# A change to a kernel

A Trainium2 kernel in raw Bass. Each change is traced through the code before it is run; then its result is given, and at the end why.

## The inputs

The reference program's inputs, by name, type and shape:

~~~text
x: float32 [6250, 256]
src: int32 [100000]
dst: int32 [100000]
edge_attr_4: float32 [100000, 4]
edge_attr_8: float32 [100000, 8]
node_vec1: float32 [6250, 1]
L0_gnn_W_gc: float32 [256, 256]
L0_gnn_b_gc: float32 [256]
L0_gnn_W_res: float32 [256, 256]
L0_gnn_b_res: float32 [256]
L0_gnn_Wg: float32 [256, 64]
L0_gnn_bg: float32 [64]
L0_gnn_w1: float32 [64, 256, 512]
L0_gnn_b1: float32 [64, 512]
L0_gnn_w2: float32 [64, 512, 256]
L0_gnn_b2: float32 [64, 256]
L0_gnn_gamma: float32 [256]
L0_gnn_beta: float32 [256]
L1_gnn_w_neigh: float32 [256, 256]
L1_gnn_w_self: float32 [256, 256]
L1_gnn_b_self: float32 [256]
L2_gnn_W_conv: float32 [256, 128]
L2_gnn_b_conv: float32 [128]
L2_gnn_W_lin: float32 [128, 256]
L2_gnn_b_lin: float32 [256]
L3_gnn_sc_w0: float32 [64, 64]
L3_gnn_sc_w1: float32 [64, 64]
L3_gnn_lin1_w0: float32 [64, 64]
L3_gnn_lin1_w1: float32 [64, 64]
L3_gnn_fc_w1: float32 [8, 64]
L3_gnn_fc_w2: float32 [64, 256]
L3_gnn_lin2_w00: float32 [64, 64]
L3_gnn_lin2_w01: float32 [64, 64]
L3_gnn_lin2_w10: float32 [64, 64]
L3_gnn_lin2_w11: float32 [64, 64]
~~~

## The kernel

This version passes the check below. Parts that the changes do not touch are left out, as marked.

~~~python
from contextlib import ExitStack
import numpy as np
import concourse.bass as bass
from concourse import mybir
F32 = mybir.dt.float32
I32 = mybir.dt.int32
U32 = mybir.dt.uint32
BF16 = mybir.dt.bfloat16
ALU = mybir.AluOpType
ACT = mybir.ActivationFunctionType
AX_X = mybir.AxisListType.X
ds = bass.ds
N = 6250
E = 100000
D = 256
P = 125
T = N // P
Q = 128
WIN = 128
# ... lines 20 to 27 stand in the diff
X_EXP = 64
HID = 512
CAP = 1024
# ... lines 31 to 40 stand in the diff
    def __call__(self, ins):
        self.n += 1
        ins.then_inc(self.sem, 1)
        self.eng.wait_ge(self.sem, self.base + self.n)
def for_tiles(eng, count, body, ahead=(), ring=2, turns=False):
# ... lines 46 to 65 left out
def staggered(count, *steps):
    most = max(lead for lead, _ in steps)
    for at in range(-most, count):
        for lead, f in steps:
            if 0 <= at + lead < count:
                f(at + lead)
def load_values(eng, row, most):
    return eng.bass.values_load_multi_w_load_instructions(
        row, engines=[eng.engine], min_val=0, max_val=most,
        skip_runtime_bounds_check_because="the table of windows is clamped to these bounds where it is written")[1]
def is_zero(turn):
    return isinstance(turn, int) and turn == 0
def carry_wait(eng, sem):
    eng.sem_inc(sem, 1)
def dram(nc, name, shape, dt=F32):
    return nc.dram_tensor(name, shape, dt, kind="Internal").ap()
def bc(ap, axis, shape):
    return ap.unsqueeze(axis).broadcast_to(shape)
class Net:
    def __init__(self, nc, ctx, a):
        self.nc, self.a = nc, a
        def sb(name, shape, dt=F32):
            return ctx.enter_context(nc.sbuf_tensor(name, shape, dt))
        self.x = sb("x_res", [P, T, D])
        self.acc_full = sb("acc", [Q, T * 2 * D])
        self.acc = self.acc_full[0:P, :]
        self.src_w = sb("src_w", [Q, WINDOWS], I32)
        self.dst_w = sb("dst_w", [Q, WINDOWS])
        self.win_tab = sb("win_tab", [1, 2 * WINDOWS], I32)
        self.ident = sb("ident", [Q, Q])
        self.iota_i = sb("iota_i", [Q, MT])
        self.first_edge = sb("first_edge", [WG, GROUPS_W], I32)
        self.base_col = sb("base_col", [WG, GROUPS_W])
        self.below = sb("below", [P, T])
        self.flag = sb("flag", [1, 1], I32)
        self.edges = dram(nc, "edges", [EPAD, 2], I32)
# ... lines 102 to 108 stand in the diff
        self.deg_in = sb("deg_in", [P, T])
        self.ra = sb("ra", [P, T])
        self.rb = sb("rb", [P, T])
# ... lines 112 to 119 left out
        self.bank = [ctx.enter_context(nc.psum_tensor(f"bank{i}", [Q, 512], F32)) for i in range(8)]
# ... lines 121 to 125 left out
class Phase:
    def __init__(self, net, name):
        self.net, self.nc, self.name = net, net.nc, name
# ... lines 129 to 137 left out
    def sb(self, name, shape, dt=F32):
        return self.ctx.enter_context(self.nc.sbuf_tensor(f"{self.name}_{name}", shape, dt))
    def sem(self, name):
        sem = self.nc.alloc_semaphore(f"{self.name}_{name}")
        self.net.used.append(sem)
        return sem
# ... lines 144 to 152 left out
def split_parts(step, dve, parts, whole):
    for k in range(3):
        step(dve.tensor_copy(parts[k], whole))
        if k < 2:
            step(dve.tensor_tensor(whole, whole, parts[k], ALU.subtract))
# ... lines 158 to 169 left out
def prepare(net, buf):
    a = net.a
    COLS = 8
    with net.phase("prep") as ph:
# ... lines 174 to 176 left out
        tiles, lanes = base[:, 3 * EC:4 * EC], base[:, 4 * EC:5 * EC]
        whole = base[:, 5 * EC:6 * EC].bitcast(I32)
# ... lines 179 to 192 left out
        below, count = net.below, ph.sb("count", [P, T])
# ... lines 194 to 202 left out
        s_step, s_hot, s_used, s_hist = ph.sem("step"), ph.sem("hot"), ph.sem("used"), ph.sem("hist")
        s_below, s_cnt, s_pairs, s_end = ph.sem("below"), ph.sem("cnt"), ph.sem("pairs"), ph.sem("end")
        s_edge = ph.sem("edge")
        s_past, s_sum, s_copies, s_zero = ph.sem("past"), ph.sem("sum"), ph.sem("copies"), ph.sem("zero")
# ... lines 207 to 209 left out
        with ph.block() as block:
# ... lines 211 to 227 left out
            def _(sp):
# ... lines 229 to 232 left out
                sp.dma_start(next_dst[P - 1:P, 0:EC - 1], dst[tail + 1:E].unsqueeze(0)).then_inc(s_ids[1], 16)
                sp.dma_start(next_dst[P - 1:P, EC - 1:EC], dst[E - 1:E].unsqueeze(0)).then_inc(s_ids[1], 16)
                sp.dma_start(ids[0], a["src"].rearrange("(p c) -> p c", c=EC)).then_inc(s_ids[0], 16)
# ... lines 236 to 243 left out
                    sp.dma_start(net.b2_parts[k], b2_parts[k][:, :]).then_inc(s_clear, 16)
                sp.wait_ge(s_clear, 16 * (MT // CLEAR) + 48)
                sp.wait_ge(s_x, 16)
# ... lines 247 to 253 stand in the diff
                              a["edge_scal_t"].rearrange("k (r n) -> (k r) n", r=32)).then_inc(s_copies, 16)
                act.wait_ge(s_copies, 48)
            @block.vector
            def _(dve):
                step = Chain(dve, s_step)
                dve.memset(zero_bf[:, :], 0.0).then_inc(s_zero, 1)
                dve.wait_ge(s_const, 7)
                dve.tensor_copy(iota_bf[:, :], net.iota_i[0:P, 0:P])
# ... lines 262 to 347 left out
    tiles, lanes = base[:, 2 * EC:3 * EC], base[:, 3 * EC:4 * EC]
    whole, place = base[:, 4 * EC:5 * EC].bitcast(I32), base[:, 5 * EC:6 * EC]
# ... lines 350 to 355 left out
        count, offset, junk = ph.sb("count", [P, T]), ph.sb("offset", [P, T]), ph.sb("junk", [P, T])
        to = [ph.sb(f"to{b}", [P, 1], I32) for b in (0, 1)]
        rec = [(ph.sb(f"ids{b}", [P, 2], I32), ph.sb(f"attr{b}", [P, 4]), ph.sb(f"scal{b}", [P, 8])) for b in (0, 1)]
        rows = [ph.sb(f"rows{b}", [P, 8]) for b in (0, 1)]
# ... lines 360 to 362 left out
        s_idle, s_grouped, s_rows = ph.sem("idle"), ph.sem("grouped"), [ph.sem("rows0"), ph.sem("rows1")]
# ... lines 364 to 386 left out
                    def stage(t, b, first):
                        if not first:
                            dve.wait_ge(s_sent[b], (t - b) * 24)
                        dve.tensor_copy(to[b][:, :], place[:, ds(t, 1)]).then_inc(s_to, 1)
# ... lines 391 to 414 left out
                    def load(t, b, first):
                        if not first:
                            sp.wait_ge(s_sent[b], (t - b) * 24)
                        for r, of in zip(rec[b], sources):
                            sp.dma_start(r[:, :], of[:, ds(t, 1), :].rearrange("p c k -> p (c k)")).then_inc(s_rec[b], 16)
# ... lines 420 to 444 left out
                    def store(t, b, first):
                        act.wait_ge(s_flat, t + 1)
                        act.dma_start(net.scal_t[:, ds(P * t, P)], cols[b][:, :]).then_inc(s_stored[b], 16)
# ... lines 448 to 450 left out
def load_windows(net):
    with net.phase("windows") as ph:
        got = [ph.sb(f"got{g}", [WG, 2 * WIN], I32) for g in range(GROUPS_W)]
        src = [ph.sb(f"src{g}", [WG, WIN]) for g in range(GROUPS_W)]
# ... lines 455 to 457 left out
        with ph.block() as block:
# ... lines 459 to 477 left out
            def _(pe):
                for g in range(GROUPS_W):
                    pe.wait_ge(s_flat, 2 * g + 2)
                    k, c = divmod(g, GROUPS_W // 2)
                    for of, to in ((src[g], of_src[k]), (dst[g], of_dst[k])):
                        pe.transpose(to[:, WG * c:WG * (c + 1)], of[:, :], net.ident[0:WG, 0:WG]).then_inc(s_turned, 1)
def node_row(view, t):
    return view[:, ds(t, 1), :].rearrange("p a d -> p (a d)")
STORE = 5
# ... lines 487 to 493 stand in the diff
    PER = WPI // GROUPS
    AHEAD = 12
    HOTS, HOT_AHEAD = 8, 6
    BANKS = 4
    with net.phase(tag) as ph:
        msg = [ph.sb(f"msg{r}", [Q, sums]) for r in range(WPI)]
        hot = [ph.sb(f"hot{r}", [Q, HOT_W]) for r in range(HOTS)]
        idx = [ph.sb(f"idx{g}", [Q, PER], I32) for g in range(GROUPS)]
        s_idx, s_idle = ph.sem("idx"), ph.sem("idle")
        s_msg = [ph.sem(f"msg{r}") for r in range(WPI)]
        s_hot, s_sum, s_add = ph.sem("hot"), ph.sem("sum"), ph.sem("add")
        s_ones, s_const, s_root, s_rooted = ph.sem("ones"), ph.sem("const"), ph.sem("root"), ph.sem("rooted")
        side = net.bank[BANKS]
        if root:
            weights, biases, to_x = root
            root_w, root_b = ph.sb("root_w", [Q, 2, D]), ph.sb("root_b", [len(biases), D])
        if shift:
            conv_b, lin_w, lin_b = shift
# ... lines 512 to 523 stand in the diff
        with ph.block() as block:
            @block.gpsimd
            def _(pool):
                if degrees:
                    for r in range(WPI):
                        pool.memset(msg[r][:, D:sums], 1.0).then_inc(s_ones, 1)
                def body(i, tile, last):
                    for g in range(GROUPS):
                        pool.wait_ge(s_idx, GROUPS * i + g + 1)
                        carry_wait(pool, s_idle)
                        for r in range(PER):
                            pool.indirect_dma_start(
                                out=msg[PER * g + r][:, 0:D], out_offset=None, in_=table[:, :],
                                in_offset=bass.IndirectOffsetOnAxis(ap=idx[g][:, r:r + 1], axis=0),
# ... lines 538 to 540 left out
            def _(dve):
                def stage(i, r):
                    if r % PER == 0:
                        dve.wait_ge(s_sum, WPI * i + r + PER)
                        dve.tensor_copy(idx[r // PER][:, :].bitcast(F32),
                                        net.src_w[:, ds(WPI * i + r, PER)].bitcast(F32)).then_inc(s_idx, 1)
                def match(i, r):
                    dve.tensor_scalar(hot[r % HOTS][:, :], net.iota_i[:, 0:HOT_W], net.dst_w[:, ds(WPI * i + r, 1)], None,
                                      ALU.is_equal).then_inc(s_hot, 1)
                def add(i, w, tile):
                    dve.wait_ge(s_sum, WPI * i + w + 1 + WPI)
                    dve.wait_ge(s_add, WPI * i + w + BANKS)
                    row, bank = node_row(acc, tile), net.bank[w % BANKS]
                    if degrees:
# ... lines 555 to 571 stand in the diff
                        add(i, w, tiles[w])
                        if w + AHEAD < WPI:
                            stage(i, w + AHEAD)
                        elif not last:
                            stage(i + 1, w + AHEAD - WPI)
                        if w + HOT_AHEAD < WPI:
# ... lines 578 to 590 stand in the diff
                    stage(0, r)
# ... lines 592 to 597 stand in the diff
                if shift:
                    dve.wait_ge(s_ones, 16 * loads)
                    dve.tensor_scalar(shift_cols[:, :], net.ones[:, 0:P], shift_c[:, :], None, ALU.mult).then_inc(s_const, 1)
                    dve.wait_ge(s_root, 1)
                iterations(dve, body)
            @block.tensor
            def _(pe):
                pe.sem_inc(s_sum, WPI)
                if degrees:
                    pe.wait_ge(s_ones, WPI + 16 * loads)
                else:
                    pe.wait_ge(s_ones, 16 * loads)
                if shift:
# ... lines 611 to 624 stand in the diff
                                pe.matmul(side[0:P, 0:D], node_cols(net, i)[:, c * P:(c + 1) * P], root_w[:, c, :],
                                          start=(c == 0), stop=False)
                            pe.matmul(side[0:P, 0:D], net.ones[0:len(biases), 0:P], root_b[:, :],
                                      start=False, stop=True).then_inc(s_root, 1)
# ... lines 629 to 646 stand in the diff
                    sp.dma_start(root_w[:, :, :], in_chunks(weights)).then_inc(s_ones, 16)
                    for k, b in enumerate(biases):
                        sp.dma_start(root_b[k:k + 1, :], b.unsqueeze(0)).then_inc(s_ones, 16)
                if shift:
# ... lines 651 to 662 stand in the diff
def node_root(net, t):
    return node_row(net.acc[:, T * D:2 * T * D].rearrange("p (t d) -> p t d", d=D), t)
def table_stage(net, tag, table, load, stage, products, scale, make_w=None, by=None, keep=True, clear=None,
                clear_sums=False, init=False, after=None):
    RING = 2 * STORE
    with net.phase(tag) as ph:
        rows = [ph.sb(f"rows{b}", [P, D]) for b in range(STORE)]
        ring = [ph.sb(f"cols{b}", [Q, 2 * P]) for b in range(STORE if not keep else 0)]
        out = [ph.sb(f"out{b}", [P, STORE, D]) for b in (0, 1)]
        stats, mv, nothing = ph.sb("stats", [P, RING, 6]), ph.sb("mv", [P, RING, 2]), ph.sb("nothing", [P, D])
        turned, product, made, beside = net.bank[0:2], net.bank[2:4], net.bank[4], net.bank[5:7]
        s_w, s_made, s_w_ready = ph.sem("w"), ph.sem("made"), ph.sem("w_ready")
        s_updated, s_stat, s_aggr, s_root, s_recip, s_norm = (ph.sem("updated"), ph.sem("stat"), ph.sem("aggr"), ph.sem("root"),
# ... lines 676 to 680 left out
        acc = net.acc_view(D)
# ... lines 682 to 752 left out
                def body(t):
                    pe.wait_ge(s_copied, t + 1)
                    if t >= 2:
                        pe.wait_ge(s_emitted, t - 1)
                        if after:
                            pe.wait_ge(s_after, t - 1)
                    products(pe, cols(t), product[t % 2], beside[t % 2]).then_inc(s_product, 1)
# ... lines 760 to 785 left out
                def add(t):
                    dve.wait_ge(s_product, t + 1)
                    after(dve, t, beside[t % 2]).then_inc(s_after, 1)
# ... lines 789 to 794 left out
def node_stage(net, tag, chunks, load, stage, products, finish, steps=0, store=None, before=None):
    with net.phase(tag) as ph:
        rows = [ph.sb(f"rows{b}", [P, chunks * Q]) for b in (0, 1)]
        cols = [ph.sb(f"cols{b}", [Q, chunks, P]) for b in (0, 1)]
        turned, product = net.bank[0:2], net.bank[2:4]
        s_w, s_staged, s_turned, s_copied = ph.sem("w"), ph.sem("staged"), ph.sem("turned"), ph.sem("copied")
# ... lines 801 to 808 left out
                    def body(g, b, first):
                        sp.wait_ge(s_finished, STORE * g + STORE)
                        sp.dma_start(tiles_of(store[0], STORE * g), store[1][b][:, :, :]).then_inc(s_stored[b], 16)
# ... lines 812 to 816 left out
                def body(t, b, first):
                    if before:
                        act.wait_ge(s_before, t + 1)
                    if not first:
                        act.wait_ge(s_turned, t - 1)
                    stage(act, t, rows[b]).then_inc(s_staged, 1)
# ... lines 823 to 831 left out
                def body(t, b, first):
                    pe.wait_ge(s_copied, t + 1)
                    if not first:
                        pe.wait_ge(s_finished, t - 1)
                    products(pe, cols[b], product[b]).then_inc(s_product, 1)
# ... lines 837 to 868 left out
        for name, _, pairs in items:
# ... lines 870 to 875 left out
def row_of(vector, parts=P):
# ... lines 877 to 879 left out
def experts(net, buf, outb):
    nc, a = net.nc, net.a
    xm = net.acc_view(D)
    with ExitStack() as ctx:
        def sb(name, shape, dt=F32):
            return ctx.enter_context(nc.sbuf_tensor(f"moe_{name}", shape, dt))
# ... lines 886 to 900 left out
        def stage(act, t, rows):
            return act.activation(rows[:, :], node_row(xm, t), ACT.Copy)
# ... lines 903 to 918 left out
            before = ph.sb("before", [P, T, X_EXP])
# ... lines 920 to 926 left out
            s_rows, s_diff, s_exp, s_zero = ph.sem("rows"), ph.sem("diff"), ph.sem("exp"), ph.sem("zero")
# ... lines 928 to 1020 left out
            s_row, s_to, s_sent = ph.sem("row"), ph.sem("to"), [ph.sem("sent0"), ph.sem("sent1")]
# ... lines 1022 to 1024 left out
                    def body(t, b, first):
                        if not first:
                            act.wait_ge(s_sent[b], (t - b) * 16)
                        act.activation(row[b][:, :], node_row(xm, t), ACT.Copy).then_inc(s_row, 1)
# ... lines 1029 to 1031 left out
                    def body(t, b, first):
                        if not first:
                            dve.wait_ge(s_sent[b], (t - b) * 16)
                        dve.tensor_copy(to[b][:, :].bitcast(F32), node_row(put, t).bitcast(F32)).then_inc(s_to, 1)
# ... lines 1036 to 1050 left out
        with net.phase("ffn") as ph:
            R = RING = 6
            KD, KH = D // Q, HID // Q
# ... lines 1054 to 1086 left out
                    def body(t, b, turn):
                        e = pool.value_load(exp_tab[0:1, ds(t, 1)], min_val=0, max_val=X_EXP - 1)
                        r = b % R
                        if not is_zero(turn):
                            pool.wait_ge(s_product, t - R + 1)
                        pool.dma_start(rows[r][:, :], buf[ds(Q * t, Q), :]).then_inc(s_in[r], 16)
                        pool.dma_start(b2[r][:, :], net.b2_parts[:, ds(e, 1), :].rearrange("k e d -> k (e d)")).then_inc(s_in[r], 16)
# ... lines 1094 to 1138 left out
                    def store(t, b, turn):
                        act.wait_ge(s_res, t + 1)
                        act.dma_start(outb[ds(Q * t, Q), :], res[b % 2][:, :]).then_inc(s_stored[b % 2], 16)
# ... lines 1142 to 1154 left out
                    def body(t, b, turn):
                        dve.wait_ge(s_product, t + 1)
                        if not (is_zero(turn) and b < 2):
                            dve.wait_ge(s_stored[b % 2], 8 * (t - b % 2))
                        dve.tensor_copy(res[b % 2][:, :], product[b % 2][:, 0:D]).then_inc(s_res, 1)
                    for_tiles(dve, MT, body, ahead=((2, copy),), ring=RING, turns=True)
        with net.phase("take") as ph:
            R = 5
# ... lines 1163 to 1165 left out
            s_of, s_got, s_y, s_step = ph.sem("of"), [ph.sem(f"got{b}") for b in range(R)], ph.sem("y"), ph.sem("step")
# ... lines 1167 to 1184 left out
                    def body(t, b, turn):
                        dve.wait_ge(s_got[b], 32 * turn + 32)
                        step = Chain(dve, s_step, t)
                        y = node_row(xm, t)
                        step(dve.scalar_tensor_tensor(y, got[b][0][:, :], gate[:, ds(t, 1), 0], y, ALU.mult, ALU.add))
                        dve.scalar_tensor_tensor(y, got[b][1][:, :], gate[:, ds(t, 1), 1], y,
                                                 ALU.mult, ALU.add).then_inc(s_y, 1)
# ... lines 1192 to 1194 left out
                    def body(t, b, turn):
                        pe.wait_ge(s_y, t + 1)
                        pe.matmul(net.bank[0][0:P, 0:D], net.ones[0:P, 0:P], node_row(xm, t),
                                  start=is_zero(t), stop=is_zero(t - (T - 1)))
                    for_tiles(pe, T, body, ring=R, turns=True)
def batch_norm(net):
# ... lines 1201 to 1203 left out
    PART = 10
    parts = [slice(t, t + PART) for t in range(0, T, PART)]
    with net.phase("bn") as ph:
        mean, scale = ph.sb("mean", [P, D]), ph.sb("scale", [P, D])
        gamma, beta = ph.sb("gamma", [P, D]), ph.sb("beta", [P, D])
        s_w, s_all, s_step, s_yc, s_sq = ph.sem("w"), ph.sem("all"), ph.sem("step"), ph.sem("yc"), ph.sem("sq")
        s_var, s_root, s_beta = ph.sem("var"), ph.sem("root"), ph.sem("beta")
        wide = [P, PART, D]
        with ph.block() as block:
# ... lines 1213 to 1236 left out
            def _(dve):
                step = Chain(dve, s_step)
                step(dve.tensor_scalar(mean[:, :], net.bank[0][0:P, 0:D], 1.0 / N, None, ALU.mult))
                for part in parts:
                    dve.tensor_tensor(y[:, part, :], y[:, part, :], bc(mean[:, :], 1, wide), ALU.subtract).then_inc(s_yc, 1)
                dve.wait_ge(s_all, 1)
                dve.tensor_scalar(scale[:, :], net.bank[1][0:P, 0:D], 1.0 / N, BN_EPS, ALU.mult, ALU.add).then_inc(s_var, 1)
                dve.wait_ge(s_root, 1)
                step(dve.reciprocal(scale[:, :], scale[:, :]))
                dve.wait_ge(s_w, 32)
                step(dve.tensor_tensor(scale[:, :], scale[:, :], gamma[:, :], ALU.mult))
                for part in parts:
                    dve.tensor_tensor(y[:, part, :], y[:, part, :], bc(scale[:, :], 1, wide), ALU.mult).then_inc(s_step, 1)
                for k, part in enumerate(parts):
# ... lines 1251 to 1403 stand in the diff
        table0, table1 = dram(nc, "table0", [N, D]), dram(nc, "table1", [N, D])
        table2, table3 = dram(nc, "table2", [N, D]), dram(nc, "table3", [N, D])
        buf, outb = dram(nc, "token_rows", [TOK_ROWS, D]), dram(nc, "expert_rows", [TOK_ROWS, D])
# ... lines 1407 to 1410 left out
        sums, rest = net.acc[:, 0:T * D], net.acc[:, T * D:2 * T * D]
        def relu_norm(act, t, rows):
            return act.activation(rows[:, :], node_row(net.x, t), ACT.Relu, bias=net.nmr[:, ds(t, 1)],
                                  scale=net.rstd[:, ds(t, 1)])
        def two_products(pe, cols, po, beside):
            for c in (0, 1):
                mm = pe.matmul(po[0:P, 0:D], cols[:, c * P:(c + 1) * P], net.got["w"][:, c, :], start=(c == 0), stop=(c == 1))
            return mm
        def whole_w(of):
# ... lines 1420 to 1433 stand in the diff
                               start=(c == 0), stop=True, skip_group_check=True)
            return mm
        table_stage(net, "tab2", table2, loader(
            ("w", [Q, 2, D], lambda w: []),
# ... lines 1438 to 1444 stand in the diff
            relu_norm3 = dict(bias=net.nmr[:, ds(t, 1)], scale=net.rstd[:, ds(t, 1)])
            xr = node_row(net.x, t)
            act.activation(rows[:, 0:MUL], xr[:, 0:MUL], ACT.Relu, **relu_norm3)
            return act.activation(rows[:, MUL:D].rearrange("p (c u) -> p c u", c=3),
                                  xr[:, MUL:D].rearrange(parts, c=3), ACT.Relu, **relu_norm3)
        def products3(pe, cols, po, beside):
            w = net.got["w"]
            for c in (0, 1):
                of = cols[:, c * P:(c + 1) * P]
                pe.matmul(po[0:P, c * Q:(c + 1) * Q], of, w[:, c, :], start=(c == 0), stop=True, skip_group_check=True)
                mm = pe.matmul(beside[0:P, c * Q:(c + 1) * Q], of, w[:, 2 + c, :], start=(c == 0), stop=True,
                               skip_group_check=True)
# ... lines 1457 to 1496 left out
        s_clip, s_root, s_step = ph.sem("clip"), ph.sem("root"), ph.sem("step")
# ... lines 1498 to 1516 left out
        s_w, s_t = ph.sem("w"), ph.sem("t")
        rows = ph.sb("rows", [T, P])
# ... lines 1519 to 1537 left out
    src, dst = np.asarray(inputs["src"]), np.asarray(inputs["dst"])
    arrays = {}
    edge_index = np.full((EPAD, 2), -1, np.int32)
# ... lines 1541 to 1568 left out
~~~

## The check

Each version is built for the chip and then run in the instruction-level simulator with its race detector on. The run must end, and the outputs must be finite and agree with the reference within bounds. A version can fail by a data race, a semaphore race, a deadlock, NaN or inf, wrong values, a read of memory that it has not written, or a refusal by the build. The simulator fills memory that was never written with NaN and refuses most reads of bytes that still belong to an earlier tile. The race detector takes semaphore waits and drains, with what follows from them, as order. Queue order serves between TensorE's matmuls and transposes, except in the row-tile case below; on another engine it does not order a compute instruction's write after an earlier compute instruction's read, whatever the distance. It also counts as data races, when nothing orders them, two engines on one PSUM bank and 32-partition quadrant, reads included; two matmuls from different row tiles of one tiling mode into one bank and quadrant; and two Pool instructions in which different Q7 cores both read or both write the same 16 partitions, the cores being counted from each operand's start partition. A wait on an engine's compute instruction covers its earlier compute instructions. Most reads of SBUF or PSUM bytes last written under another tensor's name are refused, padding included.

## Change 1, to the kernel above

~~~diff
--- before.py
+++ after.py
@@ -20,8 +20,9 @@
 WPI = 16
 WINDOWS = -(-((E + T * (WIN - 1)) // WIN) // WPI) * WPI
 STEPS = WINDOWS // WPI
-SPLIT = -(-8 * (E + WIN) // (Q * STEPS))
-EPAD = SPLIT * STEPS * Q // 8
+BATCH = 3
+BATCHES = 2 * -(-(E + WIN) // (2 * BATCH * Q))
+EPAD = BATCHES * BATCH * Q
 GROUPS_W = 8
 WG = WINDOWS // GROUPS_W
 EC = E // P
@@ -31,10 +32,11 @@
 MT = -(-((2 * N + X_EXP * (Q - 1)) // Q) // 6) * 6
 TOK_ROWS = MT * Q
 MUL = 64
+ROW = 4 * MUL + 4
 LN_EPS = 1e-5
 BN_EPS = 1e-5
 assert N == P * T and E == P * EC and T % 2 == 0 and WINDOWS == WG * GROUPS_W and WG <= Q
-assert EPAD >= E + WIN and 8 * EPAD == SPLIT * STEPS * Q
+assert EPAD >= E + WIN and 4 * STEPS < BATCHES <= 6 * STEPS and BATCHES % 2 == 0
 class Chain:
     def __init__(self, eng, sem, base=0):
         self.eng, self.sem, self.base, self.n = eng, sem, base, 0
@@ -102,7 +104,7 @@
         self.attr = dram(nc, "attr", [EPAD, 4])
         self.scal_t = dram(nc, "scal_t", [8, EPAD])
         self.b2_parts = dram(nc, "b2_parts", [3, X_EXP, D], BF16)
-        self.scal_parts = dram(nc, "scal_parts", [3, 8, EPAD], BF16)
+        self.edge_rows = dram(nc, "edge_rows", [EPAD, ROW])
         self.ones = sb("ones", [Q, Q])
         self.tri = sb("tri", [Q, Q])
         self.deg_out = sb("deg_out", [P, T])
@@ -247,7 +249,7 @@
             @block.scalar
             def _(act):
                 act.wait_ge(s_ids[1], 64)
-                for to, of, rows in ((net.edges, a["edge_index"], 208), (net.attr, a["edge_attr"], 208)):
+                for to, of, rows in ((net.edges, a["edge_index"], 192), (net.attr, a["edge_attr"], 192)):
                     act.dma_start(to.rearrange("(r n) k -> r (n k)", r=rows),
                                   of.rearrange("(r n) k -> r (n k)", r=rows)).then_inc(s_copies, 16)
                 act.dma_start(net.scal_t.rearrange("k (r n) -> (k r) n", r=32),
@@ -487,7 +489,7 @@
 HOT_W = 126
 def tiles_of(table, first):
     return table[ds(P * first, P * STORE), :].rearrange("(t p) d -> p t d", p=P)
-def aggregate(net, tag, table, degrees=False, split=False, root=None, shift=None):
+def aggregate(net, tag, table, degrees=False, root=None, shift=None, batches=(0, 0)):
     sums = D + 1 if degrees else D
     acc = net.acc_view(D)
     GROUPS = 4
@@ -512,12 +514,18 @@
             shift_c, shift_w, shift_b = ph.sb("shift_c", [Q, 1]), ph.sb("shift_w", [Q, D]), ph.sb("shift_b", [1, D])
             shift_cols = ph.sb("shift_cols", [Q, P])
         loads = 1 + len(root[1]) if root else 3 if shift else 0
-        if split:
-            whole = ph.sb("whole", [Q, SPLIT])
-            parts = [ph.sb(f"part{k}", [Q, SPLIT], BF16) for k in range(3)]
-            s_whole, s_parts, s_split = ph.sem("whole"), ph.sem("parts"), ph.sem("split")
-            flat_in = net.scal_t.rearrange("k n -> (k n)").rearrange("(p c) -> p c", p=Q)
-            flat_out = [net.scal_parts[k].rearrange("k n -> (k n)").rearrange("(p c) -> p c", p=Q) for k in range(3)]
+        first_batch, count = batches
+        fc1, fc2 = ph.sb("fc1", [8, MUL]), ph.sb("fc2", [MUL, 4, MUL])
+        scal = [ph.sb(f"scal{b}", [8, BATCH * Q]) for b in (0, 1)]
+        hid = [ph.sb(f"hid{b}", [MUL, BATCH * Q]) for b in (0, 1)]
+        made = [ph.sb(f"made{b}", [Q, BATCH, ROW]) for b in (0, 1)]
+        s_fc, s_fcs, s_in = ph.sem("fc"), ph.sem("fcs"), [ph.sem("in0"), ph.sem("in1")]
+        s_z, s_hid, s_w, s_made = ph.sem("z"), ph.sem("hid"), ph.sem("w"), ph.sem("made")
+        s_kept = [ph.sem("kept0"), ph.sem("kept1")]
+        zb, wb = net.bank[BANKS + 1], net.bank[BANKS + 2:BANKS + 4]
+        fc2_of = (0, 2, 3, 1)
+        def rows_of(j):
+            return slice((first_batch + j) * BATCH * Q, (first_batch + j + 1) * BATCH * Q)
         def iterations(eng, body):
             for i in range(STEPS):
                 body(i, i < T, i == STEPS - 1)
@@ -555,17 +563,6 @@
                         count = net.deg_in[:, ds(tile, 1)]
                         dve.tensor_tensor(count, count, bank[0:P, D:D + 1], ALU.add)
                     dve.tensor_tensor(row, row, bank[0:P, 0:D], ALU.add).then_inc(s_add, 1)
-                def split_step(i, k):
-                    if k == 0:
-                        dve.wait_ge(s_whole, 16 * i + 16)
-                        dve.wait_ge(s_parts, 48 * i + 48)
-                    else:
-                        dve.wait_ge(s_split, 5 * i + 5 + k)
-                    if k % 2 == 0:
-                        ins = dve.tensor_copy(parts[k // 2][:, :], whole[:, :])
-                    else:
-                        ins = dve.tensor_tensor(whole[:, :], whole[:, :], parts[k // 2][:, :], ALU.subtract)
-                    ins.then_inc(s_split, 1)
                 def body(i, tile, last):
                     tiles = load_values(dve, net.win_tab[0:1, ds(WPI * i, WPI)], T - 1)
                     for w in range(WPI):
@@ -578,13 +575,11 @@
                             match(i, w + HOT_AHEAD)
                         elif not last:
                             match(i + 1, w + HOT_AHEAD - WPI)
-                        if split and 1 <= w <= 9 and w % 2:
-                            split_step(i, w // 2)
-                        if w == 11 and tile and root and to_x:
+                        if w == 13 and tile and root and to_x:
                             dve.wait_ge(s_root, i + 1)
                             row = node_row(net.x, i)
                             dve.tensor_tensor(row, row, side[0:P, 0:D], ALU.add).then_inc(s_rooted, 1)
-                        if w == 11 and tile and shift:
+                        if w == 13 and tile and shift:
                             row = node_row(net.x, i)
                             dve.tensor_tensor(row, row, side[0:P, 0:D], ALU.add)
                 for r in range(0, AHEAD, PER):
@@ -592,6 +587,9 @@
                 for r in range(HOT_AHEAD):
                     match(0, r)
                 dve.sem_inc(s_add, BANKS)
+                dve.wait_ge(s_fc, 16 * 5)
+                dve.tensor_scalar(fc2[:, 0:3, :], fc2[:, 0:3, :], 1.679 * MUL ** -0.5, None, ALU.mult).then_inc(s_fcs, 1)
+                dve.tensor_scalar(fc2[:, 3, :], fc2[:, 3, :], 1.679 * MUL ** -0.5 * 3 ** -0.5, None, ALU.mult).then_inc(s_fcs, 1)
                 if degrees:
                     dve.memset(net.deg_in[:, :], 0.0).then_inc(s_const, 1)
                     dve.wait_ge(s_const, 1)
@@ -611,14 +609,33 @@
                     pe.wait_ge(s_const, 1)
                     pe.matmul(side[0:P, 0:D], shift_cols[:, :], shift_w[:, :], start=True, stop=False)
                     pe.matmul(side[0:P, 0:D], net.ones[0:1, 0:P], shift_b[:, :], start=False, stop=True).then_inc(s_root, 1)
+                def first_product(j):
+                    pe.wait_ge(s_in[j % 2], 32 * (j // 2) + 32)
+                    if j:
+                        pe.wait_ge(s_hid, j)
+                    pe.matmul(zb[0:MUL, 0:BATCH * Q], fc1[:, :], scal[j % 2][:, :], start=True, stop=True).then_inc(s_z, 1)
+                def second_product(j, c):
+                    n = BATCH * j + c
+                    pe.wait_ge(s_hid, j + 1)
+                    if n >= 2:
+                        pe.wait_ge(s_made, n - 1)
+                    pe.matmul(wb[n % 2][:, 0:4 * MUL], hid[j % 2][:, c * Q:(c + 1) * Q],
+                              fc2[:, :, :].rearrange("p b n -> p (b n)"), start=True, stop=True).then_inc(s_w, 1)
+                pe.wait_ge(s_fc, 16 * 5)
+                pe.wait_ge(s_fcs, 2)
                 def body(i, tile, last):
                     for w in range(WPI):
+                        j = 2 * i + w // 8
+                        if j < count and w % 8 == 1:
+                            first_product(j)
+                        if j < count and w % 8 >= 4 and w % 8 < 4 + BATCH:
+                            second_product(j, w % 8 - 4)
                         pe.wait_ge(s_hot, WPI * i + w + 1)
                         pe.wait_ge(s_add, WPI * i + w + 1)
                         pe.wait_ge(s_msg[w], 16 * i + 16)
                         pe.matmul(net.bank[w % BANKS][0:P, 0:sums], hot[w % HOTS][:, 0:P], msg[w][:, :],
                                   start=True, stop=True).then_inc(s_sum, 1)
-                        if w == 5 and tile and root:
+                        if w == 7 and tile and root:
                             if i:
                                 pe.wait_ge(s_rooted, i)
                             for c in (0, 1):
@@ -629,18 +646,29 @@
                 iterations(pe, body)
             @block.scalar
             def _(act):
+                def hidden(j):
+                    act.wait_ge(s_z, j + 1)
+                    if j >= 2:
+                        act.wait_ge(s_w, BATCH * (j - 1))
+                    act.activation(hid[j % 2][:, :], zb[0:MUL, 0:BATCH * Q], ACT.Silu, scale=8 ** -0.5).then_inc(s_hid, 1)
+                def keep(j, c):
+                    n = BATCH * j + c
+                    to, of = (m.rearrange("p (k h n) -> p k h n", k=2, h=2)
+                              for m in (made[j % 2][:, c, 0:4 * MUL], wb[n % 2][:, 0:4 * MUL]))
+                    act.wait_ge(s_w, n + 1)
+                    act.wait_ge(s_in[j % 2], 32 * (j // 2) + 32)
+                    act.activation(to[:, :, 0, :], of[:, :, 0, :], ACT.Copy, scale=made[j % 2][:, c, 4 * MUL:4 * MUL + 1])
+                    act.activation(to[:, :, 1, :], of[:, :, 1, :], ACT.Copy).then_inc(s_made, 1)
                 def body(i, tile, last):
-                    if root and tile and not to_x:
-                        act.wait_ge(s_root, i + 1)
-                        act.activation(node_root(net, i), side[0:P, 0:D], ACT.Copy).then_inc(s_rooted, 1)
-                    if split:
-                        act.wait_ge(s_split, 5 * i + 10)
-                        for k in range(3):
-                            act.dma_start(flat_out[k][:, ds(SPLIT * i, SPLIT)], parts[k][:, :]).then_inc(s_parts, 16)
-                if root or split:
-                    iterations(act, body)
-                if split:
-                    act.wait_ge(s_parts, 48 * STEPS + 48)
+                    for j in (2 * i, 2 * i + 1):
+                        if j < count:
+                            hidden(j)
+                            for c in range(BATCH):
+                                keep(j, c)
+                        if j % 2 == 0 and root and tile and not to_x:
+                            act.wait_ge(s_root, i + 1)
+                            act.activation(node_root(net, i), side[0:P, 0:D], ACT.Copy).then_inc(s_rooted, 1)
+                iterations(act, body)
             @block.sync
             def _(sp):
                 if root:
@@ -651,12 +679,23 @@
                     sp.dma_start(shift_c[:, :], conv_b.unsqueeze(1)).then_inc(s_ones, 16)
                     sp.dma_start(shift_w[:, :], lin_w).then_inc(s_ones, 16)
                     sp.dma_start(shift_b[:, :], lin_b.unsqueeze(0)).then_inc(s_ones, 16)
-                if split:
-                    sp.sem_inc(s_split, 5)
-                    sp.sem_inc(s_parts, 48)
-                    with sp.Fori(0, STEPS) as i:
-                        sp.wait_ge(s_split, 5 * i + 5)
-                        sp.dma_start(whole[:, :], flat_in[:, ds(SPLIT * i, SPLIT)]).then_inc(s_whole, 16)
+                sp.dma_start(fc1[:, :], net.a["L3_gnn_fc_w1"][:, :]).then_inc(s_fc, 16)
+                for k, of in enumerate(fc2_of):
+                    sp.dma_start(fc2[:, k, :], net.a["L3_gnn_fc_w2"][:, of * MUL:(of + 1) * MUL]).then_inc(s_fc, 16)
+                def load(j):
+                    if j >= 2:
+                        sp.wait_ge(s_z, j - 1)
+                        sp.wait_ge(s_kept[j % 2], 16 * (j // 2))
+                    sp.dma_start(scal[j % 2][:, :], net.scal_t[:, rows_of(j)]).then_inc(s_in[j % 2], 16)
+                    sp.dma_start(made[j % 2][:, :, 4 * MUL:ROW],
+                                 net.attr[rows_of(j), :].rearrange("(c p) k -> p c k", p=Q)).then_inc(s_in[j % 2], 16)
+                def store(j):
+                    sp.wait_ge(s_made, BATCH * (j + 1))
+                    sp.dma_start(net.edge_rows[rows_of(j), :].rearrange("(c p) k -> p c k", p=Q),
+                                 made[j % 2][:, :, :]).then_inc(s_kept[j % 2], 16)
+                staggered(count, (0, store), (2, load))
+                for b in (0, 1):
+                    sp.wait_ge(s_kept[b], 16 * (count // 2))
 def node_cols(net, t):
     return net.acc_full[:, T * D:2 * T * D].rearrange("p (t d) -> p t d", d=D)[:, ds(t, 1), 0:2 * P].rearrange(
         "p a n -> p (a n)")
@@ -1251,153 +1290,110 @@
                     dve.wait_ge(s_step, step.n + k + 1)
                     dve.wait_ge(s_beta, k + 1)
                     dve.tensor_tensor(net.x[:, part, :], net.x[:, part, :], y[:, part, :], ALU.add)
-PAIRS = 3 * 3 * 8
 BL = 8
+BLOCK = 4
 def tensor_product_edges(net, table):
-    a = net.a
     acc = net.acc_view(2 * D)
-    R = 8
+    R, RW, RM, RB = 12, 6, 3, 3
     with net.phase("tp") as ph:
-        attr = [ph.sb(f"attr{r}", [Q, 4]) for r in range(R)]
-        scal = [ph.sb(f"scal{r}", [PAIRS, WIN], BF16) for r in range(R)]
-        fc1, fc2 = ph.sb("fc1", [8, MUL]), ph.sb("fc2", [MUL, 4, MUL])
-        fc1_parts = [ph.sb(f"fc1_part{k}", [8, MUL], BF16) for k in range(3)]
-        fc1_pairs = ph.sb("fc1_pairs", [PAIRS, MUL], BF16)
-        hid = [ph.sb(f"hid{r}", [MUL, WIN]) for r in (0, 1)]
         src = [ph.sb(f"src{r}", [Q, D]) for r in range(R)]
-        idx = [ph.sb(f"idx{r}", [Q, 2], I32) for r in range(R // 2)]
-        hot = [ph.sb(f"hot{r}", [Q, P]) for r in range(R)]
-        hots = [ph.sb(f"hots{r}", [Q, 4, P]) for r in range(4)]
-        msg = [ph.sb(f"msg{r}", [Q, BL, MUL]) for r in range(4)]
-        s_fc, s_fcs, s_attr = ph.sem("fc"), ph.sem("fcs"), [ph.sem(f"attr{r}") for r in range(R)]
-        s_fc1, s_pairs = ph.sem("fc1"), ph.sem("pairs")
+        weight = [ph.sb(f"weight{r}", [Q, ROW]) for r in range(RW)]
+        idx = [ph.sb(f"idx{r}", [Q, WPI], I32) for r in (0, 1)]
+        hot = [ph.sb(f"hot{r}", [Q, BLOCK, P]) for r in range(RB)]
+        hots = [ph.sb(f"hots{r}", [Q, 3, P]) for r in range(RM)]
+        msg = [ph.sb(f"msg{r}", [Q, BL, MUL]) for r in range(RM)]
         s_idx, s_src, s_idle = ph.sem("idx"), [ph.sem(f"src{r}") for r in range(R)], ph.sem("idle")
-        s_z, s_hid, s_w = ph.sem("z"), ph.sem("hid"), ph.sem("w")
+        s_weight = [ph.sem(f"weight{r}") for r in range(RW)]
         s_hot, s_hots, s_msg, s_sum, s_add = ph.sem("hot"), ph.sem("hots"), ph.sem("msg"), ph.sem("sum"), ph.sem("add")
-        zb, wb, ab = net.bank[0:2], net.bank[2:4], net.bank[4:8]
-        LOADS = {0: 2, 2: 4, 6: 2}
-        fc2_of = (0, 2, 3, 1)
-        def fresh(first, b, n):
-            return first and b < n
+        banks = net.bank
         with ph.block() as block:
             @block.sync
             def _(sp):
-                sp.dma_start(fc1[:, :], a["L3_gnn_fc_w1"][:, :]).then_inc(s_fc, 16)
-                for k, of in enumerate(fc2_of):
-                    sp.dma_start(fc2[:, k, :], a["L3_gnn_fc_w2"][:, of * MUL:(of + 1) * MUL]).then_inc(s_fc, 16)
-                sp.wait_ge(s_fc1, 5)
-                for k in range(3):
-                    for m in range(3):
-                        row = 8 * (3 * k + m)
-                        sp.dma_start(fc1_pairs[row:row + 8, :], fc1_parts[k][:, :]).then_inc(s_pairs, 16)
-                first_edges = [None] * R
-                def body(w, b, first):
-                    if b == 0:
-                        first_edges[:] = load_values(sp, net.win_tab[0:1, ds(WINDOWS + w, R)], E)
-                    e0 = first_edges[b]
-                    if not fresh(first, b, R):
-                        sp.wait_ge(s_sum, w - R + 1)
-                    sp.dma_start(attr[b][:, :], net.attr[ds(e0, WIN), :]).then_inc(s_attr[b], 16)
-                    of = net.scal_parts.rearrange("m k n -> (m k) n")[:, ds(e0, WIN)]
-                    sp.dma_start(scal[b][:, :], of.unsqueeze(0).broadcast_to([3, PAIRS // 3, WIN])).then_inc(s_attr[b], 16)
-                for_tiles(sp, WINDOWS, body, ring=R)
+                for w in range(WINDOWS):
+                    if w % WPI == 0:
+                        first_edges = load_values(sp, net.win_tab[0:1, WINDOWS + w:WINDOWS + w + WPI], E)
+                    if w >= RW:
+                        sp.wait_ge(s_msg, w - RW + 1)
+                        sp.wait_ge(s_hots, w - RW + 1)
+                    sp.dma_start(weight[w % RW][:, :],
+                                 net.edge_rows[ds(first_edges[w % WPI], WIN), :]).then_inc(s_weight[w % RW], 16)
             @block.gpsimd
             def _(pool):
-                def body(w, b, first):
-                    if b % 2 == 0:
-                        pool.wait_ge(s_idx, w + 2)
+                for w in range(WINDOWS):
+                    if w % WPI == 0:
+                        pool.wait_ge(s_idx, w // WPI + 1)
+                        carry_wait(pool, s_idle)
+                    if w % BLOCK == 0 and w >= R:
+                        pool.wait_ge(s_msg, w - R + BLOCK)
                         carry_wait(pool, s_idle)
                     pool.indirect_dma_start(
-                        out=src[b][:, :], out_offset=None, in_=table[:, :],
-                        in_offset=bass.IndirectOffsetOnAxis(ap=idx[b // 2][:, b % 2:b % 2 + 1], axis=0)).then_inc(s_src[b], 16)
-                for_tiles(pool, WINDOWS, body, ring=R)
+                        out=src[w % R][:, :], out_offset=None, in_=table[:, :],
+                        in_offset=bass.IndirectOffsetOnAxis(ap=idx[w // WPI % 2][:, w % WPI:w % WPI + 1], axis=0),
+                    ).then_inc(s_src[w % R], 16)
             @block.scalar
             def _(act):
-                def hidden(w, b, first):
-                    act.wait_ge(s_z, w + 1)
-                    if not fresh(first, b, 2):
-                        act.wait_ge(s_w, w - 1)
-                    act.activation(hid[b % 2][:, :], zb[b % 2][0:MUL, 0:WIN], ACT.Silu, scale=8 ** -0.5).then_inc(s_hid, 1)
-                def body(w, b, first):
-                    act.wait_ge(s_hot, w + 1)
-                    act.wait_ge(s_attr[b], 4 * (w - b) + 32)
-                    if not fresh(first, b, 4):
-                        act.wait_ge(s_sum, w - 3)
-                    for c in range(4):
-                        ins = act.activation(hots[b % 4][:, c, :], hot[b][:, :], ACT.Copy, scale=attr[b][:, c:c + 1])
+                for w in range(WINDOWS):
+                    if w % BLOCK == 0:
+                        act.wait_ge(s_hot, w // BLOCK + 1)
+                    act.wait_ge(s_weight[w % RW], 16 * (w // RW) + 16)
+                    if w >= RM:
+                        act.wait_ge(s_sum, w - RM + 1)
+                    for c in range(3):
+                        ins = act.activation(hots[w % RM][:, c, :], hot[w // BLOCK % RB][:, w % BLOCK, :], ACT.Copy,
+                                             scale=weight[w % RW][:, 4 * MUL + 1 + c:4 * MUL + 2 + c])
                     ins.then_inc(s_hots, 1)
-                for_tiles(act, WINDOWS, body, ahead=((2, hidden),), ring=R)
             @block.tensor
             def _(pe):
-                def first_product(w, b, first):
-                    pe.wait_ge(s_attr[b], 4 * (w - b) + 32)
-                    if not fresh(first, b, 2):
-                        pe.wait_ge(s_hid, w - 1)
-                    pe.matmul(zb[b % 2][0:MUL, 0:WIN], fc1_pairs[:, :], scal[b][:, :], start=True, stop=True).then_inc(s_z, 1)
-                def second_product(w, b, first):
-                    pe.wait_ge(s_hid, w + 1)
-                    if not fresh(first, b, 2):
-                        pe.wait_ge(s_msg, w - 1)
-                    pe.matmul(wb[b % 2][:, 0:4 * MUL], hid[b % 2][:, :], fc2[:, :, :].rearrange("p b n -> p (b n)"),
-                              start=True, stop=True).then_inc(s_w, 1)
-                def body(w, b, first):
-                    if not fresh(first, b, 4):
-                        pe.wait_ge(s_add, w - 3)
+                for w in range(WINDOWS):
+                    if w >= len(banks):
+                        pe.wait_ge(s_add, w - len(banks) + 1)
                     pe.wait_ge(s_msg, w + 1)
+                    m, out = msg[w % RM], banks[w % len(banks)][0:P, :].rearrange("p (b n) -> p b n", n=MUL)
+                    pe.matmul(out[:, 0:4, :], hot[w // BLOCK % RB][:, w % BLOCK, :], m[:, 0:4, :], start=True, stop=False,
+                              skip_group_check=True)
                     pe.wait_ge(s_hots, w + 1)
-                    m, h = msg[b % 4], hots[b % 4]
-                    out = ab[b % 4][0:P, :].rearrange("p (b n) -> p b n", n=MUL)
-                    pe.matmul(out[:, 0:4, :], h[:, 0, :], m[:, 0:4, :], start=True, stop=False, skip_group_check=True)
                     for c in range(3):
-                        mm = pe.matmul(out[:, 4 + c:8:3 - c, :], h[:, 1 + c, :], m[:, 4:6 + c:1 + c, :],
+                        mm = pe.matmul(out[:, 4 + c:8:3 - c, :], hots[w % RM][:, c, :], m[:, 4:6 + c:1 + c, :],
                                        start=False, stop=(c == 2), skip_group_check=True)
                     mm.then_inc(s_sum, 1)
-                pe.wait_ge(s_fc, 16 * 5)
-                pe.wait_ge(s_fcs, 2)
-                pe.wait_ge(s_pairs, 16 * 9)
-                for_tiles(pe, WINDOWS, body, ahead=((3, first_product), (2, second_product)), ring=R)
             @block.vector
             def _(dve):
-                dve.wait_ge(s_fc, 16 * 5)
-                split_parts(Chain(dve, s_fc1), dve, [part[:, :] for part in fc1_parts], fc1[:, :])
-                dve.tensor_scalar(fc2[:, 0:3, :], fc2[:, 0:3, :], 1.679 * MUL ** -0.5, None, ALU.mult).then_inc(s_fcs, 1)
-                dve.tensor_scalar(fc2[:, 3, :], fc2[:, 3, :], 1.679 * MUL ** -0.5 * 3 ** -0.5, None, ALU.mult).then_inc(s_fcs, 1)
-                def stage(w, b, first):
-                    if b % 2 == 0:
-                        if not fresh(first, b, R):
-                            dve.wait_ge(s_sum, w - R + 2)
-                        dve.tensor_copy(idx[b // 2][:, :].bitcast(F32),
-                                        net.src_w[:, ds(w, 2)].bitcast(F32)).then_inc(s_idx, 2)
-                    dve.tensor_scalar(hot[b][:, :], net.iota_i[:, 0:P], net.dst_w[:, ds(w, 1)], None,
-                                      ALU.is_equal).then_inc(s_hot, 1)
-                tiles = {}
-                def add(w, tile, bank, very_first):
-                    dve.wait_ge(s_sum, w + 1)
-                    if not very_first:
-                        dve.wait_ge(s_add, w)
-                    row = node_row(acc, tile)
-                    dve.tensor_tensor(row, row, bank[0:P, :], ALU.add).then_inc(s_add, 1)
-                def body(w, b, first):
-                    dve.wait_ge(s_src[b], 2 * (w - b) + 16)
-                    dve.wait_ge(s_w, w + 1)
-                    if not fresh(first, b, 4):
-                        dve.wait_ge(s_sum, w - 3)
-                    m = msg[b % 4][:, :, :]
-                    wv = wb[b % 2][:, 0:4 * MUL].rearrange("p (b n) -> p b n", n=MUL)
-                    sv = src[b][:, :].rearrange("p (b n) -> p b n", n=MUL)
+                def stage(w):
+                    if w % WPI == 0:
+                        dve.tensor_copy(idx[w // WPI % 2][:, :].bitcast(F32),
+                                        net.src_w[:, w:w + WPI].bitcast(F32)).then_inc(s_idx, 1)
+                def match(w):
+                    if w % BLOCK == 0:
+                        if w >= RB * BLOCK:
+                            dve.wait_ge(s_sum, w - (RB - 1) * BLOCK)
+                        wide = [Q, BLOCK, P]
+                        dve.tensor_tensor(hot[w // BLOCK % RB][:, :, :], bc(net.iota_i[:, 0:P], 1, wide),
+                                          bc(net.dst_w[:, w:w + BLOCK], 2, wide), ALU.is_equal).then_inc(s_hot, 1)
+                def multiply(w):
+                    dve.wait_ge(s_src[w % R], 16 * (w // R) + 16)
+                    dve.wait_ge(s_weight[w % RW], 16 * (w // RW) + 16)
+                    if w >= RM:
+                        dve.wait_ge(s_sum, w - RM + 1)
+                    m = msg[w % RM][:, :, :]
+                    wv = weight[w % RW][:, 0:4 * MUL].rearrange("p (b n) -> p b n", n=MUL)
+                    sv = src[w % R][:, :].rearrange("p (b n) -> p b n", n=MUL)
                     dve.tensor_tensor(m[:, 0:8:4, :], wv[:, 0:2, :], sv[:, 0:1, :].broadcast_to([Q, 2, MUL]), ALU.mult)
                     quad = m.rearrange("p (g k) n -> p g k n", g=2)[:, :, 1:4, :]
                     dve.tensor_tensor(quad, bc(wv[:, 2:4, :], 2, [Q, 2, 3, MUL]),
                                       bc(sv[:, 1:4, :], 1, [Q, 2, 3, MUL]), ALU.mult).then_inc(s_msg, 1)
-                    if not fresh(first, b, 2):
-                        if b in LOADS:
-                            loaded = load_values(dve, net.win_tab[0:1, ds(w - 2, LOADS[b])], T - 1)
-                            tiles.update({b + k: tile for k, tile in enumerate(loaded)})
-                        add(w - 2, tiles[b], ab[(b - 2) % 4], fresh(first, b, 3))
-                for_tiles(dve, WINDOWS, body, ahead=((4, stage),), ring=R)
-                last = load_values(dve, net.win_tab[0:1, WINDOWS - 2:WINDOWS], T - 1)
-                for k, w in enumerate((WINDOWS - 2, WINDOWS - 1)):
-                    add(w, last[k], ab[w % 4], False)
+                tiles = {}
+                def add(w):
+                    if w % WPI == 0:
+                        loaded = load_values(dve, net.win_tab[0:1, w:w + WPI], T - 1)
+                        tiles.update(enumerate(loaded))
+                    dve.wait_ge(s_sum, w + 1)
+                    if w:
+                        dve.wait_ge(s_add, w)
+                    row = node_row(acc, tiles[w % WPI])
+                    dve.tensor_tensor(row, row, banks[w % len(banks)][0:P, :], ALU.add).then_inc(s_add, 1)
+                for w in range(0, WPI, WPI):
+                    stage(w)
+                staggered(WINDOWS, (18, stage), (9, match), (2, multiply), (0, add))
 def gnn_kernel(nc, a, out):
     with ExitStack() as ctx:
         net = Net(nc, ctx, a)
@@ -1420,14 +1416,14 @@
             return loader(("w", [Q, 2, D], lambda w: [(w[:, :, :], in_chunks(of))]))
         root_of_degree(net, "out_root", net.deg_out, ((net.root_out, ALU.max, True),))
         table_stage(net, "tab0", table0, whole_w(a["L0_gnn_W_gc"]), relu_norm, two_products, net.root_out, clear=sums)
-        aggregate(net, "agg0", table0, degrees=True,
+        aggregate(net, "agg0", table0, degrees=True, batches=(0, 2 * STEPS),
                   root=(a["L0_gnn_W_res"], (a["L0_gnn_b_gc"], a["L0_gnn_b_res"]), False))
         root_of_degree(net, "in_root", net.deg_in, ((net.root_in, ALU.max, True), (net.mean_in, ALU.max, False),
                                                     (net.root_loop, ALU.add, True)))
         experts(net, buf, outb)
         batch_norm(net)
         table_stage(net, "tab1", table1, whole_w(a["L1_w_neigh_t"]), relu_norm, two_products, None, clear=sums)
-        aggregate(net, "agg1", table1, split=True, root=(a["L1_w_self_t"], (a["L1_gnn_b_self"],), True))
+        aggregate(net, "agg1", table1, batches=(2 * STEPS, 2 * STEPS), root=(a["L1_w_self_t"], (a["L1_gnn_b_self"],), True))
         def conv_then_lin(pe, made):
             for c in (0, 1):
                 mm = pe.matmul(made[:, c * D:(c + 1) * D], net.got["conv_t"][:, c * Q:(c + 1) * Q], net.got["lin"][:, :],
@@ -1438,7 +1434,7 @@
             ("conv_t", [Q, D], lambda w: [(w[:, :], a["L2_W_conv_t"][:, :])]),
             ("lin", [Q, D], lambda w: [(w[:, :], a["L2_gnn_W_lin"][:, :])])),
             relu_norm, two_products, net.root_loop, make_w=conv_then_lin, by=net.mean_in, keep=False, init=True)
-        aggregate(net, "agg2", table2, shift=(a["L2_gnn_b_conv"], a["L2_gnn_W_lin"], a["L2_gnn_b_lin"]))
+        aggregate(net, "agg2", table2, batches=(4 * STEPS, BATCHES - 4 * STEPS), shift=(a["L2_gnn_b_conv"], a["L2_gnn_W_lin"], a["L2_gnn_b_lin"]))
         load_node_attr(net)
         parts = "p (u c) -> p c u"
         def stage3(act, t, rows):
~~~

### Trace

**Step 1. Hunks, in order.**
- Constants: `SPLIT` is replaced by `BATCH`, `BATCHES`, a new `EPAD`, `ROW` and a new assert.
- `scal_parts` is replaced by DRAM `edge_rows`, [EPAD, 260].
- `prepare`: the copies use 192 rows instead of 208.
- `aggregate`: split code removed. New buffers fc1, fc2, scal, hid, made; banks 5, 6, 7; semaphores fc, fcs, in, z, hid, w, made, kept. Root work moves to w == 7 on PE and w == 13 on DVE.
- `tensor_product_edges`: rewritten as unrolled loops with rings of 12, 6, 3, 3; all 8 banks hold sums; `stage`, `match`, `multiply`, `add` run under `staggered`.
- `gnn_kernel`: `batches` arguments.

**Step 2. Constants.** WINDOWS is 832 and STEPS is 52. BATCHES = 2·ceil(100128/768) = 262, and EPAD = 262·384 = 100608. The assert holds: 208 < 262 ≤ 312. 100608/192 = 524 and 100608/32 = 3144, both whole. The three calls cover batches 0–103, 104–207 and 208–261, so every row of `edge_rows` is written. The largest read ends at E + 128 = 100128. The counts 104, 104 and 54 are even, so the final waits `16 * (count // 2)` fit. The host code that fills the padded inputs is mostly left out; its printed line uses EPAD.

**Step 3. Space in `aggregate`.** Printed resident bytes: x 51200, acc 102400, src_w and dst_w 6656, win_tab 6656, ident/ones/tri 1536, iota 648, and about 900 of small columns: 169996. Lines 112–119 are unseen; six [P, T] columns would add 1200. The agg0 phase: msg 16·1028 = 16448, hot 8·504 = 4032, idx 64, root_w 2048, root_b 1024, fc1 256, fc2 1024, scal 3072, hid 3072, made 6240: 37280. The sum is near 208476 against about 208 KiB usable, so about 4 KiB stays free before padding; rounding to 32 bytes costs under 1 KiB. The tp phase (12288 + 6240 + 128 + 6000 + 4500 + 6144 = 35300) is smaller. It fits as far as the printed lines show.

**Step 4. Does the batch pipeline in `aggregate` order its buffers?**
- zb: `first_product(j)` waits `s_hid >= j`, so the read of batch j-1 is over. `hidden(j)` waits `s_z >= j + 1`.
- hid: `hidden(2)` waits `s_w >= 3`, all three products of batch 0.
- wb: product n waits `s_made >= n - 1`, which is keep n-2 finished.
- made: `load(2)` waits `s_kept[0] >= 16`, the store of batch 0. `keep(2, c)` waits `s_in[0] >= 64`, which follows that load. `store` waits `s_made` at 3(j+1), and that follows s_in on ACT.
- scal: `load(2)` waits `s_z >= 1`.
- fc1 and fc2: PE waits `s_fc` 80 and `s_fcs` 2.

Each s_in and s_kept semaphore has its next increment issued only after the previous count was consumed. All operands start at partition 0, so there is one row tile start. Widths 384 and 256 fp32 fit one bank.

**Step 5. Deadlock between root and batches.** PE trip i runs first_product(2i) at w=1, second products at 4, 5, 6, root at 7, then 9 and 12, 13, 14. ACT runs hidden, three keeps, the root copy, then the odd batch: the same order. `s_rooted >= i` refers to the preceding trip. DVE waits `s_root >= i + 1` at w=13, past PE's w=7. No cycle.

**Step 6. Values.** h=0 picks blocks 0 and 2, scaled by attr column 0; formerly `h[:, 0, :]` multiplied m[0:4], built from weights 0 and 2. Columns 257–259 scale `hots` for the rest. Edge c·128+p agrees between `hid` columns and rows of `made`. The arithmetic is preserved.

**Step 7. tp rings.**
- src: Pool at w=12 waits `s_msg >= 4`, so slots 0–3 are read.
- weight: waits s_msg and s_hots at w-5.
- hot: `match(12)` waits `s_sum >= 4`, the four windows of block 0; PE had waited `s_hots`, so ACT's reads are covered.
- msg and hots: wait `s_sum >= w - 2`.
- banks: PE waits `s_add >= w - 7`; `add` waits `s_sum`.

Order on DVE at `at`: match(at+9), multiply(at+2), add(at). multiply(5) needs window 2, whose multiply, match and hots lie earlier. No cycle appears.

**Step 8. idx: how often does each `stage` run?** Before the pipeline stands `for w in range(0, WPI, WPI): stage(w)`, which runs stage(0): a copy into idx[0] and s_idx = 1. Then `staggered(WINDOWS, (18, stage), ...)` has most = 18 and starts at `at = -18`, where `0 <= at + lead` is 0 ≤ 0. So `f(0)` runs: stage(0) writes idx[0] a second time and s_idx = 2. stage(16) comes at at = -2 and makes it 3.

Pool at w=0 executes `pool.wait_ge(s_idx, w // WPI + 1)`, which is s_idx ≥ 1. The first copy meets it. The gather then reads idx[0][:, 0:1]. Does anything order the second copy with that read? `stage` contains no wait. DVE goes from the first copy straight to the second, and Pool does not wait for 2 before window 16. The `carry_wait` on s_idle involves only Pool. So the write of idx[0] by DVE and its read by the gather for w=0 are unordered; equal values do not make them ordered.

**Step 9. The surplus count.** At w=16 Pool waits s_idx ≥ 2, met before stage(16). It then waits `s_msg >= 8`, multiply(7) at at = 5, after stage(16) at at = -2 on DVE, so idx[1] is covered there. At w=32, `s_msg >= 24` covers stage(32). The overwrite of idx[0] by stage(32) at at = 14 follows multiply(15), which waited for gather 15. Only the opening pair is open.

**Step 10. Operand check.** `tensor_tensor` with two fp32 broadcasts: the Trainium skill says VectorE computes in fp32, exact here. ACT and DVE read PSUM, GpSimd does not.

**Step 11. Weighing.** The batch pipeline closes, and its tightest access, `made` against its store, is covered by `s_kept`. The duplicated stage(0) leaves idx[0] written by DVE while Pool's gather may read it after s_idx ≥ 1. No wait joins them on any schedule. The forecast is a data race on idx[0] in phase tp.

Verdict before the run: it fails with a data race (chance of passing: 12 in 100).

### Result

The version failed with a data race.

~~~text
RaceCondition: Single-core race (core 0)
WRITE(tp_idx0) without proper synchronization with prior op WRITE(tp_idx0) which is DVE instruction #8448, but this WRITE is only synchronized with DVE instructions through #8447.
Prior Instruction I-93974 : DVE TensorCopy out=[dt.float32@tp_idx0_set:[[16, 128], [1, 16]]] in=[dt.float32@src_w_set:[[832, 128], [1, 16]]]  update:S[tp_idx]++1
Current Instruction I-93975 : DVE TensorCopy out=[dt.float32@tp_idx0_set:[[16, 128], [1, 16]]] in=[dt.float32@src_w_set:[[832, 128], [1, 16]]]  update:S[tp_idx]++1
~~~

## Trying a fix

Step 8 found the duplicated `stage(0)`. Both message lines are its copies into `tp_idx0`: prior I-93974, DVE #8448, comes from the opening loop, and current I-93975 from `staggered`. The detector names this DVE write pair before the gather's read. Dropping the loop cures both.

~~~diff
--- before.py
+++ after.py
@@ -1392,6 +1392,4 @@
                     row = node_row(acc, tiles[w % WPI])
                     dve.tensor_tensor(row, row, banks[w % len(banks)][0:P, :], ALU.add).then_inc(s_add, 1)
-                for w in range(0, WPI, WPI):
-                    stage(w)
                 staggered(WINDOWS, (18, stage), (9, match), (2, multiply), (0, add))
 def gnn_kernel(nc, a, out):
~~~

`staggered` still runs `stage(0)` at -18 and `stage(16)` at -2, so `s_idx` becomes 1 and 2, exactly what Pool awaits. `stage(32)` at 14 follows `multiply(15)` at 13, which awaited gather 15. No wait loses its count and no space is added. A second fault in the rest of `tp` may still show, but the other rings closed when counted. Chance of passing: 87 in 100.

The patched version passed the check.

With the loop gone `stage(0)` runs once, from `staggered`, and the pass shows that nothing else in the build, batch pipeline or rings fails the check; the patched version was not run on a chip. The patch cures the fault by dropping the repeated write rather than ordering it. It gives up no overlap and no part of the change. It does not show whether the detector would also have named the gather's read.

## Why change 1 failed

The deciding rule is the checker's, seen in the message: a VectorE write straight after another VectorE write of the same bytes must be ordered after it by a wait or a drain, or by what follows from them, even with equal values. Before the change `stage` was handed only to `for_tiles(dve, WINDOWS, body, ahead=((4, stage),), ring=R)`, with no opening call beside it, and reuse of `idx` waited on `s_sum`.

On a chip (not run) likely only the checker objects. Both copies write identical bytes, so a gather released by the first increment reads the same indices. The surplus count is covered because Pool's `s_msg` wait of 8 at window 16 comes from `multiply(7)`, after `stage(16)` in VectorE's queue, which a skill page calls strict FIFO.

The trace in hindsight. Step 8 decided it: it found `stage(0)` executed twice with no wait. It saw that DVE goes "from the first copy straight to the second", but named Pool's read as the conflict, where the message reports the two DVE writes.

Step 9 is false in "Only the opening pair is open": the pair meant was write against gather, while the two writes were open too, and so were the second copy and the gathers of windows 1 to 11, before Pool's first `s_msg` wait at window 12. Step 3 is false in "about 900 of small columns": `first_edge`, `base_col`, `flag` and five [P, T] tensors make 1068 bytes, so step 3's sum, with the six columns it supposed for the unseen lines, becomes 208644. That still fits.

The result settles the build, which step 3 left on unseen lines. The patched version leaves the batch pipeline and rings of steps 4 to 7 unchanged, and it passes. Step 2 rested partly on left-out host code.

To carry over. When a prologue is moved to a helper that starts at a negative index, run the helper's first trip and check that no prologue call is repeated; two back-to-back VectorE writes of the same bytes that no wait or drain orders, directly or through another engine, are a race to this checker even with equal values.
